# Two-layer relational graph convolution with layer norm, edge features and batch norm

A Trainium2 kernel in raw Bass, and a series of changes to it. Each change is traced through the code, then its result is given.

Each of the two layers walks the edges in tiles of 128 rows, row 0 repeating the edge before the tile, with four tiles to a group. GpSimd gathers source rows into `hb`, the vector engine adds edge features and builds relation masks in `mk` and node masks in `sm`, the tensor engine transposes and multiplies, and the scalar engine moves PSUM results into `mt`, `yb` and `ob`. A sum that runs on into the next tile is carried in row 0 of `yb`; finished sums are scattered into `acc`, plainly where the destinations are sorted and by adding DMAs where they are not. A second loop over node chunks adds the root product and collects the batch statistics. Rings of slots, reused under semaphores such as `mk_ready`, `y_ps`, `ob_ready` and `scat_out`, order the engines.

## The inputs

The reference program's inputs, by name, type and shape:

~~~text
x: float32 [50000, 128]
src: int32 [50000]
dst: int32 [50000]
edge_attr_128: float32 [50000, 128]
edge_type_8: int32 [50000]
L0_gnn_weight: float32 [2, 8, 128, 128]
L0_gnn_root: float32 [2, 128, 128]
L0_gnn_bias: float32 [2, 128]
L0_gnn_bn_gamma: float32 [2, 128]
L0_gnn_bn_beta: float32 [2, 128]
~~~

## The kernel

This version passes the check below. Parts that the changes do not touch are left out, as marked.

~~~python
import math
import concourse.bass as bass
from concourse import mybir
from contextlib import ExitStack
P = 128
FP32 = mybir.dt.float32
I32 = mybir.dt.int32
U32 = mybir.dt.uint32
BF16 = mybir.dt.bfloat16
ALU = mybir.AluOpType
ACT = mybir.ActivationFunctionType
BN_EPS = 1e-5
LN_EPS = 1e-5
def wait(eng, sem, value):
    if value > 0:
        eng.wait_ge(sem, value)
class Chain:
    def __init__(self, eng, sem):
        self.eng, self.sem, self.count = eng, sem, 0
    def mark(self, instruction):
        instruction.then_inc(self.sem, 1)
        self.count += 1
    def join(self):
        self.eng.wait_ge(self.sem, self.count)
    def link(self, instruction):
        self.mark(instruction)
        self.join()
def gnn_kernel(nc, x, src, dst, edge_attr, edge_type, weight, root, bias, gamma, beta, out):
    N, D = x.shape
    E = src.shape[0]
    L, R = weight.shape[0], weight.shape[1]
    assert D == P and edge_attr.shape == (E, D) and L == 2
    CW = 8
    F = -(-N // (P * CW)) * CW
    FE = F
    NC = F // CW
    PV = N - (P - 1) * F
    assert E == N and 0 < PV < F and PV % CW == 0
    FULL = PV // CW
    ROWS = P * (F + 2)
    PADDST = P * (F + 1)
    KEYS = (R + 1) * ROWS
    BIG = float(1 << 22)
    T = P - 1
    H = 4
    W4 = H * D
    NT = -(-E // T)
    NTP = -(-NT // P) * P
    NB = NTP // P
    NG = -(-NT // H)
    FULLB = NT // P
    assert NB == FULLB + 1 and T * (P * FULLB) + T < E
    REST = NT - FULLB * P
    ENDW = E - (T * (NT - 1) - 1)
    HB, XB, SM, OB = 14, 4, 3, 4
    SLOTS = 4
    ZW = 14 * D
    ZN = F * D // ZW
    CZ = -(-((KEYS + P) // P) // ZW)
    KEPT = 34
    ARENA = KEPT * CW * D
    def tiles(g):
        return range(g * H, min(g * H + H, NT))
    ctx = ExitStack()
    with ctx:
        def sb(name, shape, dt=FP32):
            return ctx.enter_context(nc.sbuf_tensor(name, shape, dt))
        def sem(name):
            return ctx.enter_context(nc.semaphore(name))
        def dram(name, shape):
            return nc.dram_tensor(name, shape, FP32, kind="Internal").ap()
        h1_tab = dram("h1_rows", [P * F, D])
        acc = [dram(f"acc_{l}", [P * F, D]) for l in range(L)]
        inv_tab = dram("inv_rows", [P * F + 1, 1])
        key_count = dram("key_count", [KEYS + P, 1])
        spill = dram("spill", [P, (NC - KEPT) * CW * D])
        arena = sb("arena", [P, ARENA])
        chunk_mem = sb("chunk_mem", [P, 2 * SLOTS * CW * D])
        used = {"arena": 0, "chunk": 0}
        def part(which, mem, shape, dt=FP32):
            n = math.prod(shape[1:])
            flat = mem[:, used[which]:used[which] + n]
            used[which] += n
            if dt != FP32:
                flat = flat.bitcast(dt)
            if len(shape) == 3:
                flat = flat.rearrange("p (a b) -> p a b", a=shape[1])
            if len(shape) == 4:
                flat = flat.rearrange("p (a b c) -> p a b c", a=shape[1], b=shape[2])
            return flat
        def early(shape, dt=FP32):
            return part("arena", arena, shape, dt)
        def setup(shape, dt=FP32):
            return part("chunk", chunk_mem, shape, dt)
        ident = sb("ident", [P, P])
# ... lines 96 to 120 left out
        eq = setup([P, FE])
        tmp = setup([P, FE])
        zcol = setup([P, FE])
        rank_w = setup([P, P])
        places = setup([P, P])
        places_i = setup([P, P], I32)
        same_key = setup([P, D])
        junk = setup([P, D])
        near_i = sb("near_i", [P, 2], I32)
        tails = sb("tails", [P, 2, R])
        through = sb("through", [P, 2])
        carry_in = sb("carry_in", [P, 2, R])
        row_in = setup([P, 4, P])[0:R]
        row_carry = setup([P, 2, P + 1])[0:R]
        mk_mem = early([P, 2 * R * W4])
        used["mk"] = 0
        def before_mk(shape, dt=FP32):
            return part("mk", mk_mem, shape, dt)
        tm_src = before_mk([P, NB, P + 1], I32)
# ... lines 140 to 143 left out
        dstf = before_mk([P, NB, P + 1])
        rank = before_mk([P, NB, P])
        step = before_mk([P, NB, P])
        inside = before_mk([P, NB, P])
        keep = before_mk([P, NB, P])
        kill = before_mk([P, NB, P])
        cont = sb("cont", [P, NB])
        src_t = early([P, NTP], U32)
        idx_t = early([P, NTP], U32)
        dst_t = early([P, NTP])
        ikey_t = early([P, NTP])
        inv_t = early([P, NTP])
        hb = early([P, HB, H, D])
        xb = early([P, XB, H, D])
        mt = early([P, 2, W4])
        rows_b = early([P, NB * P])[:, :].bitcast(BF16).rearrange("p (k b e) -> p k b e", k=2, b=NB)
        ident_b = early([P, P // 2])[:, :].bitcast(BF16)
        mk = mk_mem.rearrange("p (s r n) -> p s r n", s=2, r=R)
        sm = early([P, SM, W4])
        yb = early([P, 2, H, D])
        ob = early([P, OB, H, D])
# ... lines 165 to 183 left out
        def pb(name):
            return ctx.enter_context(nc.psum_tensor(name, [P, W4], FP32))
# ... lines 186 to 220 left out
        counted = sem("counted")
        cnt_got = sem("cnt_got")
        inv_ready = sem("inv_ready")
        inv_out = sem("inv_out")
        tminv_in = sem("tminv_in")
        inv_ps = sem("inv_ps")
        got = [sem(f"got{s}") for s in range(HB)]
        xb_in = [sem(f"xb_in{s}") for s in range(XB)]
        scat_out = [sem(f"scat_out{s}") for s in range(OB)]
        ve_ready = sem("ve_ready")
        sd_ready = sem("sd_ready")
        rs_ready = sem("rs_ready")
        h_ready = sem("h_ready")
# ... lines 234 to 270 left out
        def row_dma(eng, tile, a, c, semaphore, load):
            n = P if c < FULL else P - 1
            far = bass.AP(a.tensor, c * CW * D, [[F * D, n], [1, CW * D]]).rearrange("p (c d) -> p c d", d=D)
            for lo, hi in ((0, 112), (112, n)):
                o, i = (tile[lo:hi], far[lo:hi]) if load else (far[lo:hi], tile[lo:hi])
                eng.dma_start(o, i).then_inc(semaphore, 16)
        def table_dma(eng, tile, a, c, semaphore, load):
            far = bass.AP(a.tensor, c * CW * D, [[F * D, P], [1, CW * D]])
            near = tile.rearrange("p c d -> p (c d)")
            o, i = (near, far) if load else (far, near)
            eng.dma_start(o, i).then_inc(semaphore, 16)
        def slot_uses(gg, ring):
            return gg // ring + 1
        def tiles_done(gg, ring):
            return sum(len(tiles(k % NG)) for k in range(gg % ring, gg + 1, ring))
        def chunk_uses(c):
            return c // SLOTS + 1
        def xb_parts(g):
            ts = tiles(g)
            a, w = ts[0], len(ts)
            if g == 0:
                return [(1, 113, 0, 1, 0), (113, P, 0, 1, 112), (0, P, 1, w - 1, T - 1)]
            if ts[-1] == NT - 1:
                return [(0, P, a, w - 1, T * a - 1), (0, ENDW, NT - 1, 1, T * (NT - 1) - 1)]
            return [(0, P, a, w, T * a - 1)]
        def xb_count(gg):
            return 16 * sum(len(xb_parts(k % NG)) for k in range(gg % XB, gg + 1, XB))
        @block.sync
        def _(sp):
# ... lines 300 to 317 left out
            def edge_rows(g, l):
                gg = l * NG + g
                wait(sp, t_ready, gg - XB + 1)
                for lo, hi, t, w, e in xb_parts(g):
                    j = t - g * H
                    far = bass.AP(edge_attr.tensor, e * D, [[D, hi - lo], [T * D, w], [1, D]])
                    sp.dma_start(xb[lo:hi, gg % XB, j:j + w, :], far).then_inc(xb_in[gg % XB], 16)
# ... lines 325 to 332 left out
            for l in range(L):
# ... lines 334 to 342 left out
                if l == 0:
                    for c in range(NC):
# ... lines 345 to 347 left out
                        wait(sp, sT_ps, c - SLOTS + 1)
                        wait(sp, h1_out[s], 16 * (c // SLOTS))
                        table_dma(sp, ac[:, s, :, :], acc[0], c, ac_in[s], True)
                else:
                    for s in range(SLOTS):
                        last = max(k for k in range(NC) if k % SLOTS == s)
                        sp.wait_ge(h1_out[s], 16 * chunk_uses(last))
                    for c in range(NC):
                        s = c % SLOTS
                        wait(sp, hT_ps, NC + c - SLOTS + 1)
                        table_dma(sp, xc[:, s, :, :], h1_tab, c, xc_in[s], True)
                        wait(sp, sT_ps, NC + c - SLOTS + 1)
                        table_dma(sp, ac[:, s, :, :], acc[1], c, ac_in[s], True)
            sp.wait_ge(hT_ps, 2 * NC)
            for c in range(NC):
                s = c % SLOTS
                wait(sp, f_out[s], 32 * (c // SLOTS))
                row_dma(sp, xc[:, s, :, :], x, c, x_in[s], True)
                if c >= KEPT:
# ... lines 367 to 373 left out
            for s in range(SLOTS):
                last = max(k for k in range(NC) if k % SLOTS == s)
                sp.wait_ge(f_out[s], 32 * chunk_uses(last))
        @block.gpsimd
        def _(pool):
            own = Chain(pool, pool_own)
            gp = nc.gpsimd
            own.link(gp.memset(ident[:, :], 0.0))
            gp.affine_select(out=ident[:, :], in_=ident[:, :], compare_op=ALU.not_equal, fill=1.0, base=0,
                             pattern=[[-1, P]], channel_multiplier=1).then_inc(consts, 1)
            own.link(gp.memset(rank_w[:, :], float(2 * P + 1)))
            gp.affine_select(out=rank_w[:, :], in_=rank_w[:, :], compare_op=ALU.is_gt, fill=1.0, base=0,
                             pattern=[[-1, P]], channel_multiplier=1).then_inc(consts, 1)
            gp.iota(places_i[:, :], pattern=[[-1, P]], base=P, channel_multiplier=0).then_inc(consts, 1)
            gp.iota(pidx_i[:, :], pattern=[[0, 1]], base=0, channel_multiplier=1).then_inc(consts, 1)
            def at(ap):
                return bass.IndirectOffsetOnAxis(ap=ap, axis=0)
            def gather(g, t, l):
                gg = l * NG + g
                if t == g * H:
                    wait(pool, tr_ps, gg - HB + 1)
                pool.indirect_dma_start(out=hb[:, gg % HB, t - g * H, :], out_offset=None, in_=(x, h1_tab)[l],
                                        in_offset=at(src_t[:, t:t + 1])).then_inc(got[gg % HB], 16)
            def scatter(g, t, l, add):
                gg = l * NG + g
                if t == g * H:
                    pool.wait_ge(ob_ready, gg + 1)
                how = {"compute_op": ALU.add} if add else {}
                pool.indirect_dma_start(out=acc[l], out_offset=at(idx_t[:, t:t + 1]), in_=ob[:, gg % OB, t - g * H, :],
                                        in_offset=None, bounds_check=N - 1, oob_is_err=False, **how).then_inc(scat_out[gg % OB], 16)
            def scatter_alone(g, t, l):
                gg = l * NG + g
                j = t - g * H
                if j > 0:
                    pool.wait_ge(scat_out[gg % OB], 16 * (tiles_done(gg, OB) - len(tiles(g)) + j))
                elif gg > 0:
                    pool.wait_ge(scat_out[(gg - 1) % OB], 16 * tiles_done(gg - 1, OB))
                scatter(g, t, l, True)
            pool.wait_ge(src_ready, 1)
            for g in range(HB):
                for t in tiles(g):
                    gather(g, t, 0)
            def layers(put):
                for l in range(L):
                    if l == 0:
                        pool.wait_ge(acc_zero[0], 16 * ZN)
                        pool.wait_ge(idx_ready, 1)
                    else:
                        for s in range(SLOTS):
                            last = max(k for k in range(NC) if k % SLOTS == s)
                            pool.wait_ge(h1_out[s], 16 * chunk_uses(last))
                        for g in range(HB):
                            for t in tiles(g):
                                gather(g, t, l)
                        pool.wait_ge(acc_zero[1], 16 * ZN)
                    for g in range(NG):
                        for j in range(H):
                            if g + HB < NG and j < len(tiles(g + HB)):
                                gather(g + HB, (g + HB) * H + j, l)
                            if j < len(tiles(g)):
                                put(g, g * H + j, l)
            pool.wait_ge(flag_ready, 1)
            unsorted = pool.value_load(flag_i[0:1, 0:1], min_val=0, max_val=1)
            with pool.If(unsorted > 0):
                pool.wait_ge(cidx_ready, 1)
                pool.wait_ge(counts_zero, 16 * CZ)
                for j in range(FE):
                    wait(pool, counted, 16 * j)
                    pool.indirect_dma_start(out=key_count, out_offset=at(add_i[:, j:j + 1]), in_=in_tile[:, j:j + 1],
                                            in_offset=None, compute_op=ALU.add).then_inc(counted, 16)
                pool.wait_ge(counted, 16 * FE)
                for j in range(FE):
                    pool.indirect_dma_start(out=total[:, j:j + 1], out_offset=None, in_=key_count,
                                            in_offset=at(key_i[:, j:j + 1])).then_inc(cnt_got, 16)
                layers(scatter_alone)
            with pool.Else():
                layers(lambda g, t, l: scatter(g, t, l, False))
        @block.vector
        def _(dve):
# ... lines 453 to 460 left out
            v.memset(dst_i[:, :], PADDST).then_inc(blank, 1)
            v.memset(zeros[:, :], 0.0).then_inc(blank, 1)
            v.memset(xb[:, 0:2, :, :], 0.0)
            v.memset(tm_inv[:, :, :], 0.0).then_inc(blank, 1)
            v.memset(zcol[:, :], 0.0)
            own.link(v.memset(ones[:, :], 1.0))
            v.memset(inside[:, :, 1:P], 1.0)
            v.memset(inside[:, :, 0:1], 0.0)
            v.memset(step[:, :, 0:1], 0.0)
            v.memset(keep[:, :, 0:1], 0.0)
            v.memset(keep[:, :, 1:2], 1.0)
            dve.wait_ge(tm_in, 16 * 18)
            v.tensor_copy(srcf[:, :, :], tm_src[:, :, 0:P])
            own.link(v.tensor_copy(dstf[:, :, :], tm_dst[:, :, :]))
            dve.sem_inc(cols_ready, 1)
            v.tensor_copy(rows_b[:, 1, :, :], tm_type[:, :, 0:P])
            own.link(v.tensor_tensor_reduce(out=kill[:, :, 1:P], in0=dstf[:, :, 0:T], in1=dstf[:, :, 1:P], scale=1.0, scalar=0.0,
                                            op0=ALU.subtract, op1=ALU.max, accum_out=falls[:, 0:1]))
# ... lines 479 to 485 left out
            v.tensor_copy(rows_b[:, 0, :, 0:1], rank[:, :, T:P])
            own.link(v.tensor_tensor(cont[:, :].unsqueeze(2), dstf[:, :, P:P + 1], dstf[:, :, T:P], ALU.is_equal))
            for b in range(NB):
                own.mark(v.tensor_scalar(kill[:, b, :], dstf[:, b, 0:P], dstf[:, b, T:P], cont[:, b:b + 1], ALU.is_equal, ALU.mult))
            own.join()
            own.link(v.scalar_tensor_tensor(keep[:, :, :], kill[:, :, :], 0.5, keep[:, :, :], ALU.is_lt, ALU.mult))
            own.link(v.scalar_tensor_tensor(keep[:, :, :], dstf[:, :, 0:P], -BIG, keep[:, :, :], ALU.add, ALU.mult))
            dve.sem_inc(cols_ready, 1)
            dve.wait_ge(cols_ps, 1)
            v.tensor_copy(src_t[:, :], ps_t[0][:, :]).then_inc(src_ready, 1)
            own.link(v.tensor_copy(dst_t[:, :], ps_t[1][:, :]))
            dve.wait_ge(flag_ps, 1)
            v.tensor_scalar(flag_i[:, :], ps_s[0][0:1, 0:1], 0.5, None, ALU.is_gt).then_inc(flag_ready, 1)
            dve.wait_ge(cols_ps, 2)
            v.tensor_copy(ikey_t[:, :], ps_o[0][:, :])
            own.link(v.tensor_scalar(idx_t[:, :], ps_y[0][:, :], BIG, None, ALU.add))
            dve.wait_ge(consts, 4)
            v.tensor_copy(ident_b[:, :], ident[:, :])
            v.tensor_copy(pidx[:, :], pidx_i[:, :])
            own.link(v.tensor_copy(places[:, :], places_i[:, :]))
            v.memset(places[:, 0:1], 0.0)
            dve.wait_ge(idx_in, 16 * 8)
            v.tensor_copy(dst_x[:, 0:1], near_i[:, 0:1])
            v.tensor_copy(dst_x[:, FE + 1:FE + 2], near_i[:, 1:2])
            v.tensor_copy(type_f[:, :], type_i[:, :])
# ... lines 511 to 513 left out
            ways = ((as_prev[:, :], slice(None), FE - 1), (as_next[:, :], slice(None, None, -1), 0))
            def scan(to, same, add, initial, way):
                return v.tensor_tensor_scan(to[:, way], same[:, way], add[:, way], initial, ALU.mult, ALU.add)
            for w, (same, way, end) in enumerate(ways):
# ... lines 518 to 542 left out
            with dve.If(unsorted > 0):
# ... lines 544 to 546 left out
                dve.sem_inc(keys_ready, 1)
                def over_equal(col, weights, how, val, n):
                    dve.wait_ge(keyb_ps, n + 1)
                    slow.link(v.tensor_scalar(same_key[:, :], ps_t[n % 2][:, 0:D], col, None, ALU.is_equal))
                    dve.sem_inc(keyb_read, 1)
                    slow.link(v.tensor_tensor_reduce(out=junk[:, :], in0=same_key[:, :], in1=weights[:, :], scale=1.0, scalar=0.0,
                                                     op0=ALU.mult, op1=how, accum_out=val))
# ... lines 554 to 560 left out
                v.tensor_copy(add_i[:, :], run[:, :]).then_inc(cidx_ready, 1)
                for t in range(NTP):
                    over_equal(dst_t[:, t:t + 1], places, ALU.max, ikey_t[:, t:t + 1], FE + t)
                dve.sem_inc(rep_ready, 1)
                firsts = keep[:, :, :].rearrange("p b t -> p (b t)")
                slow.link(v.tensor_scalar(firsts, ikey_t[:, :], pidx[:, 0:1], float(P), ALU.add, ALU.is_equal))
                slow.link(v.scalar_tensor_tensor(firsts, dst_t[:, :], -BIG, firsts, ALU.add, ALU.mult))
                slow.link(v.tensor_scalar(idx_t[:, :], firsts, BIG, None, ALU.add))
                dve.wait_ge(rep_ps, 1)
                slow.link(v.tensor_copy(rows_b[:, 0, :, :].rearrange("p b e -> p (b e)"), ps_y[0][:, :]))
                slow.link(v.memset(ikey_t[0:1, :], -1.0))
                dve.wait_ge(cnt_got, 16 * FE)
            dve.sem_inc(idx_ready, 1)
            dve.sem_inc(meta_ready, 1)
            own.link(v.tensor_scalar(total[:, :], total[:, :], 1.0, None, ALU.max))
            v.reciprocal(inv[:, :], total[:, :]).then_inc(inv_ready, 1)
            dve.wait_ge(inv_ps, 1)
            own.link(v.tensor_copy(inv_t[:, :], ps_y[0][:, :]))
            own.link(v.memset(inv_t[0:1, :], 1.0))
            def flat(ap):
                return ap.rearrange("p c d -> p (c d)")
            def group_stats(g):
                dve.wait_ge(got[g % HB], 16 * tiles_done(g, HB))
                w = len(tiles(g))
                for j in range(w):
                    own.mark(v.bn_stats(st6[:, j, :], hb[:, g % HB, j, :]))
                own.join()
                for j in range(w):
                    own.mark(v.bn_aggr(mv[:, j, :], st6[:, j, :]))
                own.join()
                v.tensor_scalar(ve[:, 0:w], mv[:, 0:w, 1], LN_EPS, None, ALU.add).then_inc(ve_ready, 1)
            def group_scales(g):
                w = len(tiles(g))
                wait(dve, h_ready, g - 1)
                dve.wait_ge(sd_ready, g + 1)
                own.link(v.reciprocal(rstd[:, g % 2, 0:w], sd[:, 0:w]))
                v.scalar_tensor_tensor(nmr[:, g % 2, 0:w], mv[:, 0:w, 0], -1.0, rstd[:, g % 2, 0:w],
                                       ALU.mult, ALU.mult).then_inc(rs_ready, 1)
            def edge_sum(g, l):
                gg = l * NG + g
# ... lines 601 to 603 left out
                if l == 0:
                    dve.wait_ge(h_ready, g + 1)
                    dve.wait_ge(xb_in[gg % XB], xb_count(gg))
                    v.tensor_tensor(flat(h4), flat(h4), flat(x4), ALU.add).then_inc(t_ready, 1)
                else:
                    dve.wait_ge(got[gg % HB], 16 * tiles_done(gg, HB))
                    own.link(v.tensor_tensor(h4, h4, bn_b[:, 0, :].unsqueeze(1).to_broadcast([P, w, D]), ALU.mult))
                    own.link(v.tensor_tensor(h4, h4, bn_b[:, 1, :].unsqueeze(1).to_broadcast([P, w, D]), ALU.add))
                    dve.wait_ge(xb_in[gg % XB], xb_count(gg))
                    v.scalar_tensor_tensor(flat(h4), flat(h4), 0.0, flat(x4), ALU.max, ALU.add).then_inc(t_ready, 1)
            def by_type(g, l):
                gg = l * NG + g
                n = len(tiles(g)) * D
                dve.wait_ge(types_ps, gg + 1)
                dve.wait_ge(m_ready, gg + 1)
                wait(dve, y_ps, gg - 1)
                for r in range(R):
                    ins = v.scalar_tensor_tensor(mk[:, gg % 2, r, 0:n], ps_type[gg % 2][:, 0:n], float(r), mt[:, gg % 2, 0:n],
                                                 ALU.is_equal, ALU.mult)
                ins.then_inc(mk_ready, 1)
            def same_node(g, l):
                gg = l * NG + g
                if gg >= SM:
                    k = gg - SM
                    dve.wait_ge(o_ps, (k // NG) * NT + tiles(k % NG)[-1] + 1)
                dve.wait_ge(keys_ps, gg + 1)
                for t in tiles(g):
                    c = slice((t - g * H) * D, (t - g * H + 1) * D)
                    ins = v.tensor_scalar(sm[:, gg % SM, c], ps_key[:, c], ikey_t[:, t:t + 1], inv_t[:, t:t + 1],
                                          ALU.is_equal, ALU.mult)
                ins.then_inc(s_ready, 1)
            for l in range(L):
                for i in range(-3, NG):
# ... lines 637 to 646 left out
                def row_stats(c):
                    s = c % SLOTS
                    dve.wait_ge(xc_in[s], 32 * chunk_uses(c))
                    for j in range(CW):
                        own.mark(v.bn_stats(st6[:, j, :], xc[:, s, j, :]))
                    own.join()
                    for j in range(CW):
                        own.mark(v.bn_aggr(mv[:, j, :], st6[:, j, :]))
                    own.join()
                    v.tensor_scalar(ve[:, :], mv[:, :, 1], LN_EPS, None, ALU.add).then_inc(nve_ready, 1)
                def row_scales(c):
                    wait(dve, nh_ready, c - 1)
                    dve.wait_ge(nsd_ready, c + 1)
                    own.link(v.reciprocal(rstd[:, c % 2, :], sd[:, :]))
                    v.scalar_tensor_tensor(nmr[:, c % 2, :], mv[:, :, 0], -1.0, rstd[:, c % 2, :], ALU.mult, ALU.mult).then_inc(nrs_ready, 1)
                def add_own(c, l=l):
                    s = c % SLOTS
                    cc = l * NC + c
                    dve.wait_ge(ac_in[s], 16 * (l * chunk_uses(NC - 1 - (NC - 1 - s) % SLOTS) + chunk_uses(c)))
                    for q in range(2):
                        dve.wait_ge(own_ps, 2 * cc + q + 1)
                        rows = flat(ac[:, s, q * H:q * H + H, :])
                        v.tensor_tensor(rows, rows, ps_o[q][:, :], ALU.add).then_inc(sum_ready, 1)
                def features(c):
                    n = P if c < FULL else P - 1
                    for q in range(2):
                        if l == 0:
                            dve.wait_ge(sT_ps, c + 1)
                            rows = ps_s[q][:, :]
                        else:
                            dve.wait_ge(keep_ready, 2 * c + q + 1)
                            rows = (kept[:, c, :] if c < KEPT else spare[:, (c - KEPT) % 2, :])[:, q * W4:(q + 1) * W4]
                        ins = v.bn_stats(bstat[:, 2 * c + q, :], rows.rearrange("p (w d) -> p w d", d=D)[:, :, 0:n])
                        ins.then_inc(stat_read, 1)
                for c in range(NC + 4):
# ... lines 682 to 687 left out
                    if c >= 4:
                        features(c - 4)
                dve.wait_ge(params_in, 16 * 5 * L)
                dve.wait_ge(stat_read, 2 * NC * (l + 1))
                own.link(v.bn_aggr(bmv[:, :], bstat[:, :, :].rearrange("p n k -> p (n k)")))
                v.tensor_scalar(bsd[:, :], bmv[:, 1:2], BN_EPS, None, ALU.add).then_inc(bn_var, 1)
                own.link(v.tensor_tensor(mean_b[:, :], bmv[:, 0:1], vec[:, 3 * l:3 * l + 1], ALU.add))
                own.link(v.tensor_tensor(dev_b[:, :], vec[:, 3 * l:3 * l + 1], mean_b[:, :], ALU.subtract))
# ... lines 696 to 698 left out
                v.scalar_tensor_tensor(bn_col[:, l, 1:2], dev_b[:, :], bn_col[:, l, 0:1], vec[:, 3 * l + 2:3 * l + 3],
                                       ALU.mult, ALU.add).then_inc(bn_ready, 1)
                if l == 0:
                    dve.wait_ge(bnb_ps, 1)
                    own.link(v.tensor_copy(bn_b[:, :, :].rearrange("p k d -> p (k d)"), ps_o[0][:, 0:2 * D]))
                    dve.sem_inc(bnb_ready, 1)
            for c in range(NC):
                s = c % SLOTS
                dve.wait_ge(x_in[s], 32 * chunk_uses(c))
                for q in range(2):
                    dve.wait_ge(fT_ps, 2 * c + q + 1)
                    rows = flat(xc[:, s, q * H:q * H + H, :])
                    v.tensor_tensor(rows, rows, ps_t[q][:, :], ALU.add).then_inc(f_ready, 1)
        @block.scalar
        def _(act):
            a_ = nc.scalar
            act.wait_ge(blank, 2)
            for a in range(ZN):
                act.dma_start(bass.AP(acc[0].tensor, a * ZW, [[F * D, P], [1, ZW]]), zeros[:, :]).then_inc(acc_zero[0], 16)
                if a == 0:
                    for l in range(L):
                        with nc.allow_non_contiguous_dma(reason="single columns, once"):
                            for k, p in enumerate((bias, gamma, beta)):
                                act.dma_start(vec[:, 3 * l + k:3 * l + k + 1],
                                              p[l, :].rearrange("(d u) -> d u", u=1)).then_inc(params_in, 16)
                        act.dma_start(w_sb[l][:, :].rearrange("d (r o) -> d r o", r=R),
                                      weight[l].rearrange("r d o -> d r o")).then_inc(params_in, 16)
                        act.dma_start(root_sb[:, l * D:(l + 1) * D], root[l]).then_inc(params_in, 16)
                    act.dma_start(bass.AP(inv_tab.tensor, 0, [[1, 1], [1, 1]]), zeros[0:1, 0:1]).then_inc(inv_out, 16)
            n = (KEYS + P) // P
            counts = key_count.rearrange("(p c) u -> p (c u)", p=P)
            for a in range(0, n, ZW):
                b = min(n, a + ZW)
                act.dma_start(counts[:, a:b], zeros[:, 0:b - a]).then_inc(counts_zero, 16)
            def root_of(g):
                w = len(tiles(g))
                act.wait_ge(ve_ready, g + 1)
                a_.activation(sd[:, 0:w], ve[:, 0:w], ACT.Sqrt).then_inc(sd_ready, 1)
            def normalised(g):
                act.wait_ge(rs_ready, g + 1)
                for j in range(len(tiles(g))):
                    row = hb[:, g % HB, j, :]
                    ins = a_.activation(row, row, ACT.Relu, scale=rstd[:, g % 2, j:j + 1], bias=nmr[:, g % 2, j:j + 1])
                ins.then_inc(h_ready, 1)
            def message(g, l):
                gg = l * NG + g
                n = len(tiles(g)) * D
                act.wait_ge(tr_ps, gg + 1)
                wait(act, mk_ready, gg - 1)
                a_.activation(mt[:, gg % 2, 0:n], ps_turn[:, 0:n], ACT.Relu).then_inc(m_ready, 1)
            def products_out(g, l):
                gg = l * NG + g
                w = len(tiles(g))
                act.wait_ge(y_ps, gg + 1)
                if gg >= 2:
                    act.wait_ge(o_ps, ((gg - 2) // NG) * NT + tiles((gg - 2) % NG)[-1] + 1)
                a_.activation(yb[:, gg % 2, 0:w, :].rearrange("p w d -> p (w d)"), ps_y[gg % 2][:, 0:w * D],
                              ACT.Copy).then_inc(yb_ready, 1)
            def carry(g, j, l):
                t = g * H + j
                if t >= NT - 1:
                    return
                gg = l * NG + g
                n = l * NG + (t + 1) // H
                act.wait_ge(o_ps, l * NT + t + 1)
                act.wait_ge(yb_ready, n + 1)
                a_.activation(yb[0:1, n % 2, (t + 1) % H, :], ps_o[gg % 2][0:1, j * D:(j + 1) * D], ACT.Copy).then_inc(carried, 1)
            def sums_out(g, l):
                gg = l * NG + g
                w = len(tiles(g))
                act.wait_ge(o_ps, l * NT + tiles(g)[-1] + 1)
                if gg >= OB:
                    act.wait_ge(scat_out[gg % OB], 16 * tiles_done(gg - OB, OB))
                a_.activation(ob[:, gg % OB, 0:w, :].rearrange("p w d -> p (w d)"), ps_o[gg % 2][:, 0:w * D],
                              ACT.Copy).then_inc(ob_ready, 1)
            for l in range(L):
# ... lines 775 to 792 left out
                def own_rows(c, l=l):
                    cc = l * NC + c
                    for q in range(2):
                        act.wait_ge(hT_ps, cc + 1)
                        wait(act, own_ps, 2 * (cc - 2) + q + 1)
                        part_ = ht[:, c % 2, q * W4:(q + 1) * W4]
                        if l == 0:
                            ins = a_.activation(part_, ps_t[q][:, :], ACT.Copy)
                        else:
                            ins = a_.activation(part_, ps_t[q][:, :], ACT.Relu, scale=bn_col[:, 0, 0:1], bias=bn_col[:, 0, 1:2])
                        ins.then_inc(hT_ready, 1)
                def rows_scaled(c):
                    s = c % SLOTS
                    act.wait_ge(nrs_ready, c + 1)
                    for j in range(CW):
                        row = xc[:, s, j, :]
                        ins = a_.activation(row, row, ACT.Relu, scale=rstd[:, c % 2, j:j + 1], bias=nmr[:, c % 2, j:j + 1])
                    ins.then_inc(nh_ready, 1)
                def store_sums(c):
                    s = c % SLOTS
                    act.wait_ge(sum_ready, 2 * c + 2)
                    table_dma(act, ac[:, s, :, :], h1_tab, c, h1_out[s], False)
# ... lines 815 to 829 left out
                for c in range(NC + 3):
                    if l == 0:
                        if c < NC:
                            act.wait_ge(nve_ready, c + 1)
                            a_.activation(sd[:, :], ve[:, :], ACT.Sqrt).then_inc(nsd_ready, 1)
                        if 0 <= c - 1 < NC:
                            own_rows(c - 1)
# ... lines 837 to 845 left out
                act.wait_ge(bn_var, l + 1)
                a_.activation(bsq[:, :], bsd[:, :], ACT.Sqrt).then_inc(bn_sd, 1)
            act.wait_ge(bn_ready, 2)
            for c in range(NC + 1):
                if c < NC:
# ... lines 851 to 854 left out
                    for q in range(2):
                        part_ = sums[:, q * W4:(q + 1) * W4]
                        a_.activation(part_, part_, ACT.Identity, scale=bn_col[:, 1, 0:1], bias=bn_col[:, 1, 1:2]).then_inc(aff_ready, 1)
                if c >= 1:
                    s = (c - 1) % SLOTS
# ... lines 860 to 862 left out
        def _(pe):
            te = nc.tensor
            def on_all(to, col):
                return te.matmul(to, col.to_broadcast([P, P]), ident[:, :], start=True, stop=True)
            def cols(bank, of):
                for b in range(NB):
                    last = te.transpose(bank[:, b * P:(b + 1) * P], of[:, b, 0:P], ident[:, :])
                return last
            pe.wait_ge(consts, 4)
            pe.wait_ge(cols_ready, 1)
            cols(ps_t[0], srcf)
            cols(ps_t[1], dstf).then_inc(cols_ps, 1)
            pe.wait_ge(falls_ready, 1)
            te.matmul(ps_s[0][:, 0:1], ones[:, :], falls[:, :], start=True, stop=True).then_inc(flag_ps, 1)
            pe.wait_ge(cols_ready, 2)
            cols(ps_o[0], rank)
            cols(ps_y[0], keep).then_inc(cols_ps, 1)
            pe.wait_ge(tails_ready, 1)
            for w in range(2):
                te.matmul(ps_y[1][0:R, w * P:(w + 1) * P], tails[:, w, :], ident[:, :], start=True, stop=True)
                last = te.matmul(ps_y[1][0:R, (2 + w) * P:(3 + w) * P], through[:, w:w + 1].to_broadcast([P, R]), ident[:, :],
                                 start=True, stop=True)
            last.then_inc(rows_ps, 1)
            pe.wait_ge(carries_ready, 1)
            for w in range(2):
                last = te.matmul(ps_s[1][:, w * R:(w + 1) * R], row_carry[:, w, w:w + P], ident[0:R, 0:R], start=True, stop=True)
            last.then_inc(carries_ps, 1)
            pe.wait_ge(flag_ready, 1)
            unsorted = pe.value_load(flag_i[0:1, 0:1], min_val=0, max_val=1)
            with pe.If(unsorted > 0):
                pe.wait_ge(keys_ready, 1)
                for n in range(FE + NTP):
                    wait(pe, keyb_read, n - 1)
                    col = key[:, n:n + 1] if n < FE else dst_t[:, n - FE:n - FE + 1]
                    on_all(ps_t[n % 2][:, 0:D], col).then_inc(keyb_ps, 1)
                pe.wait_ge(keyb_read, FE + NTP)
                pe.wait_ge(rep_ready, 1)
                cols(ps_y[0], ikey_t[:, :].rearrange("p (b t) -> p b t", b=NB)).then_inc(rep_ps, 1)
            pe.wait_ge(tminv_in, 32)
            cols(ps_y[0], tm_inv).then_inc(inv_ps, 1)
            pe.wait_ge(params_in, 16 * 5 * L)
            pe.wait_ge(meta_ready, 1)
            def turn(g, l):
                gg = l * NG + g
                pe.wait_ge(t_ready, gg + 1)
                wait(pe, m_ready, gg)
                for j in range(len(tiles(g))):
                    last = te.transpose(ps_turn[:, j * D:(j + 1) * D], hb[:, gg % HB, j, :], ident[:, :])
                last.then_inc(tr_ps, 1)
            def spread(bank, k, g):
                for t in tiles(g):
                    j = t - g * H
                    last = te.matmul(bank[:, j * D:(j + 1) * D], ident_b[:, t % P:t % P + 1].to_broadcast([P, P]),
                                     rows_b[:, k, t // P, :], start=True, stop=True)
                return last
            def types(g, l):
                gg = l * NG + g
                wait(pe, mk_ready, gg - 1)
                spread(ps_type[gg % 2], 1, g).then_inc(types_ps, 1)
            def keys(g, l):
                gg = l * NG + g
                wait(pe, s_ready, gg)
                spread(ps_key, 0, g).then_inc(keys_ps, 1)
            def products(g, j, l):
                gg = l * NG + g
                if j >= len(tiles(g)):
                    return
                c = slice(j * D, (j + 1) * D)
                if j == 0:
                    pe.wait_ge(mk_ready, gg + 1)
                    wait(pe, yb_ready, gg - 1)
                for r in range(R):
                    last = te.matmul(ps_y[gg % 2][:, c], mk[:, gg % 2, r, c], w_sb[l][:, r * D:(r + 1) * D],
                                     start=r == 0, stop=r == R - 1)
                if j == len(tiles(g)) - 1:
                    last.then_inc(y_ps, 1)
            def node_sums(g, j, l):
                gg = l * NG + g
                t = g * H + j
                if j >= len(tiles(g)):
                    return
                c = slice(j * D, (j + 1) * D)
                if j == 0:
                    pe.wait_ge(yb_ready, gg + 1)
                    pe.wait_ge(s_ready, gg + 1)
                    wait(pe, ob_ready, gg - 1)
                if t > 0:
                    pe.wait_ge(carried, l * (NT - 1) + t)
                te.matmul(ps_o[gg % 2][:, c], sm[:, gg % SM, c], yb[:, gg % 2, j, :], start=True, stop=True).then_inc(o_ps, 1)
            for l in range(L):
                for i in range(-2, NG + 1):
# ... lines 954 to 963 left out
                def rows_turned(c, l=l):
                    cc = l * NC + c
                    s = c % SLOTS
                    if l == 0:
                        pe.wait_ge(nh_ready, c + 1)
                    else:
                        pe.wait_ge(xc_in[s], 32 * chunk_uses(NC - 1 - (NC - 1 - s) % SLOTS) + 16 * chunk_uses(c))
                    wait(pe, hT_ready, 2 * cc)
                    for j in range(CW):
                        last = te.transpose(ps_t[j // H][:, (j % H) * D:(j % H + 1) * D], xc[:, s, j, :], ident[:, :])
                    last.then_inc(hT_ps, 1)
                def own_product(c, l=l):
                    cc = l * NC + c
                    for q in range(2):
                        pe.wait_ge(hT_ready, 2 * cc + q + 1)
                        wait(pe, sum_ready, 2 * (cc - 1) + q + 1)
                        for j in range(H):
                            k = (q * H + j) * D
                            last = te.matmul(ps_o[q][:, j * D:(j + 1) * D], ht[:, c % 2, k:k + D], root_sb[:, l * D:(l + 1) * D],
                                             start=True, stop=True)
                        last.then_inc(own_ps, 1)
                def sums_turned(c, l=l):
                    cc = l * NC + c
                    s = c % SLOTS
                    pe.wait_ge(sum_ready, 2 * cc + 2)
                    if l == 0:
                        wait(pe, stat_read, 2 * c)
                    else:
                        pe.wait_ge(stat_read, 2 * NC)
                        wait(pe, keep_ready, 2 * c)
                    for j in range(CW):
                        last = te.transpose(ps_s[j // H][:, (j % H) * D:(j % H + 1) * D], ac[:, s, j, :], ident[:, :])
                    last.then_inc(sT_ps, 1)
# ... lines 997 to 1021 left out
_INS = ['x', 'src', 'dst', 'edge_attr_128', 'edge_type_8', 'L0_gnn_weight', 'L0_gnn_root', 'L0_gnn_bias',
        'L0_gnn_bn_gamma', 'L0_gnn_bn_beta']
def kernel(**inputs):
# ... lines 1025 to 1030 left out
    for name in _INS:
        a = _np.ascontiguousarray(inputs[name])
        arrays[f"in_{name}_dram"] = a
        args.append(nc.dram_tensor(f"in_{name}_dram", a.shape, _mybir.dt.from_np(a.dtype), kind="ExternalInput").ap())
    out = nc.dram_tensor("out_0_dram", inputs["x"].shape, _mybir.dt.float32, kind="ExternalOutput").ap()
# ... lines 1036 to 1039 left out
~~~

## The check

Each version is built for the chip and then run in the instruction-level simulator with its race detector on. The run must end, and the outputs must be finite and agree with the reference within bounds. A version can fail by a data race (a PSUM bank conflict among them), a semaphore race, a deadlock, NaN or inf, wrong values, a read of memory that it has not written, or a refusal by the build. The simulator fills memory that was never written with NaN and refuses most reads of bytes that still belong to an earlier tile.

## Change 1, to the kernel above

~~~diff
--- before.py
+++ after.py
@@ -41,6 +41,7 @@
     PADDST = P * (F + 1)
     KEYS = (R + 1) * ROWS
     BIG = float(1 << 22)
+    SPARE_ROW = P * F
     T = P - 1
     H = 4
     W4 = H * D
@@ -70,7 +71,7 @@
         def dram(name, shape):
             return nc.dram_tensor(name, shape, FP32, kind="Internal").ap()
         h1_tab = dram("h1_rows", [P * F, D])
-        acc = [dram(f"acc_{l}", [P * F, D]) for l in range(L)]
+        acc = [dram(f"acc_{l}", [P * F + NTP * P, D]) for l in range(L)]
         inv_tab = dram("inv_rows", [P * F + 1, 1])
         key_count = dram("key_count", [KEYS + P, 1])
         spill = dram("spill", [P, (NC - KEPT) * CW * D])
@@ -147,6 +148,8 @@
         inside = before_mk([P, NB, P])
         keep = before_mk([P, NB, P])
         kill = before_mk([P, NB, P])
+        spare_i = before_mk([P, NB, P], I32)
+        spare_row = before_mk([P, NB, P])
         cont = sb("cont", [P, NB])
         src_t = early([P, NTP], U32)
         idx_t = early([P, NTP], U32)
@@ -384,6 +387,7 @@
             own.link(gp.memset(rank_w[:, :], float(2 * P + 1)))
             gp.affine_select(out=rank_w[:, :], in_=rank_w[:, :], compare_op=ALU.is_gt, fill=1.0, base=0,
                              pattern=[[-1, P]], channel_multiplier=1).then_inc(consts, 1)
+            gp.iota(spare_i[:, :, :], pattern=[[P * P, NB], [1, P]], base=SPARE_ROW, channel_multiplier=P).then_inc(consts, 1)
             gp.iota(places_i[:, :], pattern=[[-1, P]], base=P, channel_multiplier=0).then_inc(consts, 1)
             gp.iota(pidx_i[:, :], pattern=[[0, 1]], base=0, channel_multiplier=1).then_inc(consts, 1)
             def at(ap):
@@ -398,9 +402,9 @@
                 gg = l * NG + g
                 if t == g * H:
                     pool.wait_ge(ob_ready, gg + 1)
-                how = {"compute_op": ALU.add} if add else {}
+                how = {"compute_op": ALU.add, "bounds_check": N - 1, "oob_is_err": False} if add else {}
                 pool.indirect_dma_start(out=acc[l], out_offset=at(idx_t[:, t:t + 1]), in_=ob[:, gg % OB, t - g * H, :],
-                                        in_offset=None, bounds_check=N - 1, oob_is_err=False, **how).then_inc(scat_out[gg % OB], 16)
+                                        in_offset=None, **how).then_inc(scat_out[gg % OB], 16)
             def scatter_alone(g, t, l):
                 gg = l * NG + g
                 j = t - g * H
@@ -469,6 +473,8 @@
             v.memset(step[:, :, 0:1], 0.0)
             v.memset(keep[:, :, 0:1], 0.0)
             v.memset(keep[:, :, 1:2], 1.0)
+            dve.wait_ge(consts, 5)
+            own.mark(v.tensor_copy(spare_row[:, :, :], spare_i[:, :, :]))
             dve.wait_ge(tm_in, 16 * 18)
             v.tensor_copy(srcf[:, :, :], tm_src[:, :, 0:P])
             own.link(v.tensor_copy(dstf[:, :, :], tm_dst[:, :, :]))
@@ -489,7 +495,9 @@
                 own.mark(v.tensor_scalar(kill[:, b, :], dstf[:, b, 0:P], dstf[:, b, T:P], cont[:, b:b + 1], ALU.is_equal, ALU.mult))
             own.join()
             own.link(v.scalar_tensor_tensor(keep[:, :, :], kill[:, :, :], 0.5, keep[:, :, :], ALU.is_lt, ALU.mult))
-            own.link(v.scalar_tensor_tensor(keep[:, :, :], dstf[:, :, 0:P], -BIG, keep[:, :, :], ALU.add, ALU.mult))
+            own.link(v.tensor_tensor(kill[:, :, :], dstf[:, :, 0:P], spare_row[:, :, :], ALU.subtract))
+            own.link(v.tensor_tensor(keep[:, :, :], kill[:, :, :], keep[:, :, :], ALU.mult))
+            own.link(v.tensor_tensor(keep[:, :, :], keep[:, :, :], spare_row[:, :, :], ALU.add))
             dve.sem_inc(cols_ready, 1)
             dve.wait_ge(cols_ps, 1)
             v.tensor_copy(src_t[:, :], ps_t[0][:, :]).then_inc(src_ready, 1)
@@ -498,8 +506,7 @@
             v.tensor_scalar(flag_i[:, :], ps_s[0][0:1, 0:1], 0.5, None, ALU.is_gt).then_inc(flag_ready, 1)
             dve.wait_ge(cols_ps, 2)
             v.tensor_copy(ikey_t[:, :], ps_o[0][:, :])
-            own.link(v.tensor_scalar(idx_t[:, :], ps_y[0][:, :], BIG, None, ALU.add))
-            dve.wait_ge(consts, 4)
+            own.link(v.tensor_copy(idx_t[:, :], ps_y[0][:, :]))
             v.tensor_copy(ident_b[:, :], ident[:, :])
             v.tensor_copy(pidx[:, :], pidx_i[:, :])
             own.link(v.tensor_copy(places[:, :], places_i[:, :]))
@@ -868,7 +875,7 @@
                 for b in range(NB):
                     last = te.transpose(bank[:, b * P:(b + 1) * P], of[:, b, 0:P], ident[:, :])
                 return last
-            pe.wait_ge(consts, 4)
+            pe.wait_ge(consts, 5)
             pe.wait_ge(cols_ready, 1)
             cols(ps_t[0], srcf)
             cols(ps_t[1], dstf).then_inc(cols_ps, 1)
~~~

The change appends spare rows to `acc` and, for sorted input, sends sums that are not kept to them instead of dropping them by a bounds check. Two things are to be checked: whether rows written by unordered scatters, `PADDST` included, are disjoint wherever that matters, and whether the arithmetic through `kill`, `keep` and `spare_row` gives `idx_t` the exact intended row.

`spare_i` holds `SPARE_ROW` plus `P * P` per block, `P` per partition and 1 per place: one row for each tile and place, ending at the last row of the enlarged `acc`. Node rows lie below `P * F`, and `table_dma` reads nothing above. `PADDST` is `P * F + P`, the spare row of tile 1, place 0, which `keep[:, :, 0:1]` always sends there. For sorted input, filler in the last tile would name it too if `keep` were 1 there, but `kill` makes it 0. `spill` needs `NC` above 34, so there are over 70 groups, and `sums_out` of group 4 waits for `scat_out[0]` at 64, all of group 0. Later scatters follow its `ob_ready`, so even such a write would be ordered after tile 1's.

`consts` receives five increments and both waits ask for 5; `own.link` on `dstf` joins the copy's mark. With `keep` 1 the chain gives `dst - spare + spare`, with 0 it gives `spare`. A 512-column bank limits `NTP` to 512, so indices stay below 131072. The Trainium skill ("VectorE: DVE Perf Modes") has integers exact below 2^24. The adding branch still rebuilds `idx_t` with `BIG` under its bounds check.

Verdict: it passes the check.

Result: the version passed the check.

## Change 2, on top of change 1

~~~diff
--- before.py
+++ after.py
@@ -473,8 +473,6 @@
             v.memset(step[:, :, 0:1], 0.0)
             v.memset(keep[:, :, 0:1], 0.0)
             v.memset(keep[:, :, 1:2], 1.0)
-            dve.wait_ge(consts, 5)
-            own.mark(v.tensor_copy(spare_row[:, :, :], spare_i[:, :, :]))
             dve.wait_ge(tm_in, 16 * 18)
             v.tensor_copy(srcf[:, :, :], tm_src[:, :, 0:P])
             own.link(v.tensor_copy(dstf[:, :, :], tm_dst[:, :, :]))
~~~

The change removes the vector engine's wait for `consts` at 5 and the copy of `spare_i` into `spare_row`. Two things are to be checked: whether the later reads of `ident`, `pidx_i` and `places_i` are still ordered after their writes through `cols_ps`, and whether `spare_row` holds the spare row numbers when the operations on `kill` and `keep` read it.

The pool queue still issues five instructions with `.then_inc(consts, 1)`, those for `ident`, `pidx_i` and `places_i` among them. The tensor engine runs `pe.wait_ge(consts, 5)` before its first transpose, and only later transposes raise `cols_ps` to 1 and 2. The vector engine copies `ident`, `pidx_i` and `places_i` after `dve.wait_ge(cols_ps, 2)`. These reads remain ordered through the tensor engine, so the removed wait does them no harm.

`spare_row` is a `before_mk` part, a range of `mk_mem` inside `arena`. `used["mk"]` advances with each part, so no sibling shares its words. The removed `tensor_copy` was its only writer; the `iota` still fills `spare_i`, which nothing reads now. The `mk` view lies over the same words, but `by_type` writes it in the layer loops, further down the vector engine's program.

The line `own.link(v.tensor_tensor(kill[:, :, :], dstf[:, :, 0:P], spare_row[:, :, :], ALU.subtract))` therefore reads words of `arena` that nothing has written. It comes before the second increment of `cols_ready`, and the simulator refuses the read there.

Verdict: it reads memory that it has not written, or goes out of bounds.

Result: the version read memory that it had not written, or went out of bounds.

~~~text
RuntimeError: Attempt to read data for sbuf tensor arena (id: 6) accessed memory that's uninitialized
~~~

## Change 3, on top of change 1

~~~diff
--- before.py
+++ after.py
@@ -125,6 +125,9 @@
         rank_w = setup([P, P])
         places = setup([P, P])
         places_i = setup([P, P], I32)
+        spare_i = setup([P, P], I32)
+        spare_row = setup([P, P])
+        spare_col = setup([P, 1])
         same_key = setup([P, D])
         junk = setup([P, D])
         near_i = sb("near_i", [P, 2], I32)
@@ -148,8 +151,6 @@
         inside = before_mk([P, NB, P])
         keep = before_mk([P, NB, P])
         kill = before_mk([P, NB, P])
-        spare_i = before_mk([P, NB, P], I32)
-        spare_row = before_mk([P, NB, P])
         cont = sb("cont", [P, NB])
         src_t = early([P, NTP], U32)
         idx_t = early([P, NTP], U32)
@@ -387,7 +388,7 @@
             own.link(gp.memset(rank_w[:, :], float(2 * P + 1)))
             gp.affine_select(out=rank_w[:, :], in_=rank_w[:, :], compare_op=ALU.is_gt, fill=1.0, base=0,
                              pattern=[[-1, P]], channel_multiplier=1).then_inc(consts, 1)
-            gp.iota(spare_i[:, :, :], pattern=[[P * P, NB], [1, P]], base=SPARE_ROW, channel_multiplier=P).then_inc(consts, 1)
+            gp.iota(spare_i[:, :], pattern=[[1, P]], base=SPARE_ROW, channel_multiplier=0).then_inc(consts, 1)
             gp.iota(places_i[:, :], pattern=[[-1, P]], base=P, channel_multiplier=0).then_inc(consts, 1)
             gp.iota(pidx_i[:, :], pattern=[[0, 1]], base=0, channel_multiplier=1).then_inc(consts, 1)
             def at(ap):
@@ -402,7 +403,7 @@
                 gg = l * NG + g
                 if t == g * H:
                     pool.wait_ge(ob_ready, gg + 1)
-                how = {"compute_op": ALU.add, "bounds_check": N - 1, "oob_is_err": False} if add else {}
+                how = {"compute_op": ALU.add} if add else {}
                 pool.indirect_dma_start(out=acc[l], out_offset=at(idx_t[:, t:t + 1]), in_=ob[:, gg % OB, t - g * H, :],
                                         in_offset=None, **how).then_inc(scat_out[gg % OB], 16)
             def scatter_alone(g, t, l):
@@ -420,7 +421,7 @@
             def layers(put):
                 for l in range(L):
                     if l == 0:
-                        pool.wait_ge(acc_zero[0], 16 * ZN)
+                        pool.wait_ge(acc_zero[0], 16 * ZN + 16)
                         pool.wait_ge(idx_ready, 1)
                     else:
                         for s in range(SLOTS):
@@ -429,7 +430,7 @@
                         for g in range(HB):
                             for t in tiles(g):
                                 gather(g, t, l)
-                        pool.wait_ge(acc_zero[1], 16 * ZN)
+                        pool.wait_ge(acc_zero[1], 16 * ZN + 16)
                     for g in range(NG):
                         for j in range(H):
                             if g + HB < NG and j < len(tiles(g + HB)):
@@ -474,7 +475,7 @@
             v.memset(keep[:, :, 0:1], 0.0)
             v.memset(keep[:, :, 1:2], 1.0)
             dve.wait_ge(consts, 5)
-            own.mark(v.tensor_copy(spare_row[:, :, :], spare_i[:, :, :]))
+            own.mark(v.tensor_copy(spare_row[:, :], spare_i[:, :]))
             dve.wait_ge(tm_in, 16 * 18)
             v.tensor_copy(srcf[:, :, :], tm_src[:, :, 0:P])
             own.link(v.tensor_copy(dstf[:, :, :], tm_dst[:, :, :]))
@@ -495,9 +496,9 @@
                 own.mark(v.tensor_scalar(kill[:, b, :], dstf[:, b, 0:P], dstf[:, b, T:P], cont[:, b:b + 1], ALU.is_equal, ALU.mult))
             own.join()
             own.link(v.scalar_tensor_tensor(keep[:, :, :], kill[:, :, :], 0.5, keep[:, :, :], ALU.is_lt, ALU.mult))
-            own.link(v.tensor_tensor(kill[:, :, :], dstf[:, :, 0:P], spare_row[:, :, :], ALU.subtract))
+            spares = spare_row[:, :].unsqueeze(1).to_broadcast([P, NB, P])
+            own.link(v.tensor_tensor(kill[:, :, :], dstf[:, :, 0:P], spares, ALU.subtract))
             own.link(v.tensor_tensor(keep[:, :, :], kill[:, :, :], keep[:, :, :], ALU.mult))
-            own.link(v.tensor_tensor(keep[:, :, :], keep[:, :, :], spare_row[:, :, :], ALU.add))
             dve.sem_inc(cols_ready, 1)
             dve.wait_ge(cols_ps, 1)
             v.tensor_copy(src_t[:, :], ps_t[0][:, :]).then_inc(src_ready, 1)
@@ -506,9 +507,10 @@
             v.tensor_scalar(flag_i[:, :], ps_s[0][0:1, 0:1], 0.5, None, ALU.is_gt).then_inc(flag_ready, 1)
             dve.wait_ge(cols_ps, 2)
             v.tensor_copy(ikey_t[:, :], ps_o[0][:, :])
-            own.link(v.tensor_copy(idx_t[:, :], ps_y[0][:, :]))
+            own.link(v.tensor_copy(pidx[:, :], pidx_i[:, :]))
+            own.link(v.tensor_scalar(spare_col[:, :], pidx[:, :], float(SPARE_ROW), None, ALU.add))
+            own.link(v.tensor_scalar(idx_t[:, :], ps_y[0][:, :], spare_col[:, 0:1], None, ALU.add))
             v.tensor_copy(ident_b[:, :], ident[:, :])
-            v.tensor_copy(pidx[:, :], pidx_i[:, :])
             own.link(v.tensor_copy(places[:, :], places_i[:, :]))
             v.memset(places[:, 0:1], 0.0)
             dve.wait_ge(idx_in, 16 * 8)
@@ -571,8 +573,8 @@
                 dve.sem_inc(rep_ready, 1)
                 firsts = keep[:, :, :].rearrange("p b t -> p (b t)")
                 slow.link(v.tensor_scalar(firsts, ikey_t[:, :], pidx[:, 0:1], float(P), ALU.add, ALU.is_equal))
-                slow.link(v.scalar_tensor_tensor(firsts, dst_t[:, :], -BIG, firsts, ALU.add, ALU.mult))
-                slow.link(v.tensor_scalar(idx_t[:, :], firsts, BIG, None, ALU.add))
+                slow.link(v.scalar_tensor_tensor(firsts, dst_t[:, :], spare_col[:, 0:1], firsts, ALU.subtract, ALU.mult))
+                slow.link(v.tensor_scalar(idx_t[:, :], firsts, spare_col[:, 0:1], None, ALU.add))
                 dve.wait_ge(rep_ps, 1)
                 slow.link(v.tensor_copy(rows_b[:, 0, :, :].rearrange("p b e -> p (b e)"), ps_y[0][:, :]))
                 slow.link(v.memset(ikey_t[0:1, :], -1.0))
@@ -732,6 +734,8 @@
                                       weight[l].rearrange("r d o -> d r o")).then_inc(params_in, 16)
                         act.dma_start(root_sb[:, l * D:(l + 1) * D], root[l]).then_inc(params_in, 16)
                     act.dma_start(bass.AP(inv_tab.tensor, 0, [[1, 1], [1, 1]]), zeros[0:1, 0:1]).then_inc(inv_out, 16)
+            for l in range(L):
+                act.dma_start(bass.AP(acc[l].tensor, SPARE_ROW * D, [[2 * D, P], [1, 2 * D]]), zeros[:, 0:2 * D]).then_inc(acc_zero[l], 16)
             n = (KEYS + P) // P
             counts = key_count.rearrange("(p c) u -> p (c u)", p=P)
             for a in range(0, n, ZW):
~~~

The change computes spare rows per partition rather than per tile and position, zeroes them in `acc`, and drops the bounds check from adding scatters too. Two things are to be checked: whether the zeroing counted in `acc_zero` covers every spare row an adding scatter reads, and whether plain scatters of different tiles that name the same spare row are ordered wherever the race detector requires it.

The new DMA for each layer covers `[[2 * D, P], [1, 2 * D]]` from `SPARE_ROW * D`, which is 256 rows. The spare rows are `SPARE_ROW` to `SPARE_ROW + 127`, and `PADDST` is `SPARE_ROW + 128`, so all are zeroed. Each such DMA adds 16 to its `acc_zero[l]`, and both waits rise by 16. `scatter_alone` also waits for the preceding scatter, so the adding branch is covered.

In the sorted branch `keep[:, :, 0:1]` is 0 in every tile, so place 0 of every tile gets index `SPARE_ROW`. Tiles 0 and 1 both belong to group 0. `scatter` waits for `ob_ready` only where `t == g * H`, so nothing before tile 1's scatter waits on `scat_out[0]`; only a `gather` stands between them. The Trainium skill ("DMA: Bandwidth & Descriptors") says that one queue or engine does not order two DMAs' writes; the completion semaphore does.

Tile 1's write of that row of `acc[0]` thus races with tile 0's. `table_dma` stops below `P * F` and plain scatters read nothing there, so a chip's result would be unharmed; it is the race detector's rule that is broken.

Verdict: it fails with a data race.

Result: the version failed with a data race.

~~~text
RaceCondition: Single-core race (core 0)
WRITE(acc_0) without proper synchronization with prior op WRITE(acc_0) that updates scat_out0 to 16, but this WRITE only waited on scat_out0 >= 0. Both are SDMA packets (numbered per (queue, engine) ring, over the whole run, in the order their producers registered them): prior is packet #57 on SWDGE queue 0 (qPoolDynamic) engine 0; current is packet #59 on SWDGE queue 0 (qPoolDynamic) engine 0: same ring (engine 0), but no packet from #57 up to (not including) #59 carries DMB or WB, and a bit on the later packet itself orders nothing before it. Remedy: DMB or WB on the earlier packet (or one b [cut]
[cut]
~~~
